# A change to a kernel

A Trainium2 kernel in raw Bass. Each change is traced through the code before it is run; then its result is given, and at the end why.

## The inputs

The reference program's inputs, by name, type and shape:

~~~text
x: float32 [128, 32, 512]
cond_512: float32 [128, 64]
L0_cond_weights: float32 [4, 32, 32, 3]
L0_cond_biases: float32 [4, 32]
L0_cond_mod_w: float32 [4, 32, 64]
L0_cond_mod_b: float32 [4, 32]
L0_ffn_w_gate_up: float32 [2752, 512]
L0_ffn_w_down: float32 [512, 1376]
L1_cond_weights: float32 [4, 32, 32, 3]
L1_cond_biases: float32 [4, 32]
L1_cond_mod_w: float32 [4, 32, 64]
L1_cond_mod_b: float32 [4, 32]
L1_ffn_up: float32 [16, 32, 128]
L1_ffn_down: float32 [16, 128, 32]
L1_ffn_perm: int32 [512]
~~~

## The kernel

This version passes the check below. Parts that the changes do not touch are left out, as marked.

~~~python
from contextlib import ExitStack
import numpy as np
import concourse.bass as bass
from concourse import mybir
F32 = mybir.dt.float32
F32R = mybir.dt.float32r
I32 = mybir.dt.int32
ALU = mybir.AluOpType
ACT = mybir.ActivationFunctionType
BATCH, CH, LEN = 128, 32, 512
P = 128
J = 4
NBLK = LEN // J
STYLE = 64
KT = 3
LAYERS = 4
SCALE = float(1.0 / np.sqrt(CH * KT ** 2))
EPS = 1e-8
BLUR = [0.125, 0.375, 0.375, 0.125]
TB = 16
TOK = TB * CH
TURNS = BATCH // TB
GB = 4
GROUPS = BATCH // GB
SUBS = TB // GB
# ... lines 26 to 33 left out
HEADS, HM = 16, 128
# ... lines 35 to 37 left out
A0, A1, A2, A3, D3, D1, S2, S3 = range(8)
# ... lines 39 to 49 left out
class Sems:
    def __init__(self, ctx, nc, L):
        def sem(name):
            return ctx.enter_context(nc.semaphore(f"{name}_{L}"))
        self.style_in = sem("style_in")
        self.lift_in = sem("lift_in")
        self.net_in = sem("net_in")
        self.vec = sem("vec")
        self.roots = sem("roots")
        self.prods = sem("prods")
        self.net = sem("net")
        self.a4_out = sem("a4_out")
        self.edge_out = sem("edge_out")
        self.piece_in = [sem(f"piece_in{i}") for i in range(4)]
        self.piece_hi = sem("piece_hi")
        self.piece_lo = sem("piece_lo")
# ... lines 66 to 68 left out
        self.res_in = [sem(f"res_in{s}") for s in range(SUBS)]
        self.out_done = [sem(f"out_done{s}") for s in range(SUBS)]
# ... lines 71 to 81 left out
        if L == 0:
# ... lines 83 to 88 left out
            self.ends_kept = sem("ends_kept")
        else:
            self.up_high = sem("up_high")
            self.gathers = sem("gathers")
            self.onehot = sem("onehot")
            self.perm_ready = sem("perm_ready")
            self.t_high = sem("t_high")
            self.t_ready = sem("t_ready")
            self.sum_ready = sem("sum_ready")
            self.y_high = sem("y_high")
            self.y_ready = sem("y_ready")
# ... lines 100 to 107 stand in the diff
        self.g0, self.groups = g0, groups
        self.one_chunks = [(g, 16) for g in range(0, groups, 16)]
        self.v_chunks = [(g, 8) for g in range(0, groups, 8)]
        n1, n3 = len(self.one_chunks), len(self.v_chunks)
        self.before = vec_before
        self.x = self.before + 3
        self.one = self.x + 2 * n1 + 2
# ... lines 115 to 126 left out
def build(nc, d, out):
# ... lines 128 to 134 left out
    V = nc.vector
    with ExitStack() as top:
        def sb(name, shape, dt=F32, c=top):
            return c.enter_context(nc.sbuf_tensor(name, shape, dt))
        bank = [top.enter_context(nc.psum_tensor(f"bank{i}", [P, 512], F32)) for i in range(8)]
        sems = [Sems(top, nc, L) for L in range(2)]
# ... lines 141 to 145 left out
        tab = sb("tab", [P, A3 + 1, BATCH])
# ... lines 147 to 153 left out
        a4t = sb("a4t", [BATCH, CH])
# ... lines 155 to 181 left out
        def by_layer(v):
            return v.rearrange("p (l n) -> p l n", l=LAYERS)
        sj, dj, va = (by_layer(fa[:, n:n + 512]) for n in (0, 512, 1024))
# ... lines 185 to 189 left out
        tab2 = by_layer(fb[:, 1536:2048])
        class Link:
            def __init__(self, eng, vec):
                self.eng, self.vec, self.done = eng, vec, 0
            def __call__(self, ins):
                self.done += 1
                ins.then_inc(self.vec, 1)
                self.eng.wait_ge(self.vec, self.done)
            def at(self, step):
                assert self.done == step, (self.done, step)
# ... lines 200 to 204 left out
        def load_lifts(sp, L):
            S = sems[L]
            for dst, src in ((w2r[:], d["w2r"][L]), (coef[:], d["coef"]), (w4[:], d["w4"][L]),
                             (bias[:], d["bias"][L]), (ident[:], d["ident"]), (lift1, d["lift1"][L]),
                             (lift3a[:], d["lift3a"][L]), (lift3b[:], d["lift3b"][L])):
                sp.dma_start(dst, src).then_inc(S.lift_in, 16)
        N_STYLE, N_LIFT = 4, 8
        def load_a4(q, L, t):
            q.dma_start(a4[:], a4_dram[L].rearrange("b o -> (b o)")[bass.ds(t * TOK, TOK)]
                        .partition_broadcast(KT * CH)).then_inc(sems[L].a4_in, 16)
# ... lines 215 to 221 left out
        def style_products(pe, L, b):
# ... lines 223 to 225 left out
            last.then_inc(sems[L].prods, 1)
        def style_sums(pe, L, b):
            pe.wait_ge(sems[L].vec, STEP_SQ)
# ... lines 229 to 231 left out
            last.then_inc(sems[L].prods, 1)
        def style_flip(pe, L, b):
            pe.wait_ge(sems[L].vec, STEP_TAB)
            pe.wait_ge(sems[L].lift_in, 16 * N_LIFT)
            nc.tensor.transpose(b[:, 0:CH], tab2[0:CH, 0, :], ident[0:CH, 0:CH]).then_inc(sems[L].prods, 1)
# ... lines 237 to 243 stand in the diff
            link(V.tensor_tensor(wsq[:, :, 0, :], wio[:, :, 0, :], wio[:, :, 1, :], ALU.add))
            link(V.tensor_tensor(wsq[:, :, 0, :], wsq[:, :, 0, :], wio[:, :, 2, :], ALU.add))
# ... lines 246 to 279 stand in the diff
                    w = w2r[p0:p0 + m, k, :].unsqueeze(1).to_broadcast([m, TL, CH])
                    f = coef[p0:p0 + m, which, k, :].unsqueeze(2).to_broadcast([m, TL, CH])
                    if k == 0:
                        link(V.tensor_tensor(lift, w, f, ALU.mult))
                    else:
# ... lines 285 to 297 stand in the diff
            hh, st = divmod(n, 3)
            if n > 0:
                pe.wait_ge(S.kept, STEPS * t + n)
# ... lines 301 to 315 left out
        def first_matrix(dve, L, t, hh):
# ... lines 317 to 319 left out
            V.tensor_tensor(r0.rearrange("p (b o) -> p b o", b=HB), w, f, ALU.mult).then_inc(S.seed, 1)
            dve.wait_ge(S.a4_in, 16 * t + 16)
            dve.wait_ge(S.seed, 4 * t + 2 * hh + 1)
            V.tensor_tensor(r0, r0, a4[:, hh * HN:(hh + 1) * HN], ALU.mult).then_inc(S.seed, 1)
# ... lines 324 to 340 left out
        def net_tiles(steps, one, two, ta, bd, e, banks, net_in):
            G = steps.groups
# ... lines 343 to 351 left out
        def net_products(pe, L, T, stage):
            S = sems[L]
            bd, at = T["bd"], T["steps"]
            G = at.groups
# ... lines 356 to 382 left out
            if stage == 5:
# ... lines 384 to 387 left out
                last.then_inc(S.net, 1)
        def net_values(dve, L, T, link, stage):
            S = sems[L]
            at = T["steps"]
            G = at.groups
# ... lines 393 to 401 left out
            def blur(dst, src, n, gain):
# ... lines 403 to 410 left out
            if stage == 0:
# ... lines 412 to 414 left out
                else:
                    dve.wait_ge(sems[0].ends_kept, at.g0 + G)
# ... lines 417 to 421 left out
            if stage == 1:
                for c, (g0, gn) in enumerate(at.one_chunks):
                    dve.wait_ge(S.net, at.p1 + c + 1)
# ... lines 425 to 428 left out
            if stage == 2:
                for c, (g0, gn) in enumerate(at.one_chunks):
                    dve.wait_ge(S.net, at.p2 + 2 * c + 1)
                    evacuate(banks[2 * c], ny[:, g0:g0 + gn, :, 0:17:2], g0, gn, 9, A2, 1)
                    dve.wait_ge(S.net, at.p2 + 2 * c + 2)
                    evacuate(banks[2 * c + 1], ny[:, g0:g0 + gn, :, 1:17:2], g0, gn, 8, A2, 1)
# ... lines 435 to 440 stand in the diff
                link.at(at.z)
            if stage == 3:
                for c, (g0, gn) in enumerate(at.v_chunks):
                    dve.wait_ge(S.net, at.p3 + c + 1)
                    evacuate(banks[c], nv[:, g0:g0 + gn, :, :], g0, gn, NV, A3, 2)
# ... lines 446 to 451 stand in the diff
                dve.wait_ge(S.net, at.p4 + 1)
                src = banks[0][:, 0:SEG * G * J].rearrange("p (s g j) -> p s g j", s=SEG, j=J)
                d3 = tg[:, D3, own].unsqueeze(1).unsqueeze(3).to_broadcast([P, SEG, G, J])
                link(V.tensor_tensor(no, src, d3, ALU.mult))
                link(V.tensor_scalar(no, no, bias[:, 3:4], None, ALU.add))
                link.at(at.o)
            if stage == 5:
                dve.wait_ge(S.net, at.p5 + 1)
# ... lines 460 to 463 left out
        def net_left(pe, L, T, stage):
            at = T["steps"]
            pe.wait_ge(sems[L].vec, (at.x, at.one, at.y, at.v, at.o, at.edge)[stage])
        def store_edges(sp, L, T, stored):
            at = T["steps"]
            sp.wait_ge(sems[L].vec, at.edge)
            G = at.groups
# ... lines 471 to 485 left out
        def load_res(sp, L, t, s, res):
            NR = res.shape[1]
            x_rows = x_of[L].rearrange("b c j n -> (b c) (j n)")
            sp.dma_start(res[:, s % NR, :], x_rows[bass.ds(t * TOK + s * P, P), :]).then_inc(sems[L].res_in[s % NR], 16)
        def store_out(sp, L, t, s, res):
            NR = res.shape[1]
            y_rows = y_of[L].rearrange("b c j n -> (b c) (j n)")
            sp.wait_ge(sems[L].out_ready, SUBS * t + s + 1 + OUT0)
            sp.dma_start(y_rows[bass.ds(t * TOK + s * P, P), :], res[:, s % NR, :]).then_inc(sems[L].out_done[s % NR], 16)
        def reload_res(sp, L, t, s, res):
            NR = res.shape[1]
            if L == 0:
                sp.wait_ge(sems[L].ends_kept, SUBS * t + s + 1)
            sp.wait_ge(sems[L].out_done[s % NR], 16 * (SUBS // NR * t + s // NR + 1))
            load_res(sp, L, *((t, s + NR) if s + NR < SUBS else (t + 1, s + NR - SUBS)), res)
        def sync_turn(sp, L, t, res, edges=None):
# ... lines 502 to 516 left out
        def convolve(pe, L, t, zero_rows=None):
# ... lines 518 to 521 left out
            for g in range(SUBS):
                if g % 2 == 0:
                    pe.wait_ge(S.e_in[g // 2], 16 * E_DMAS * t + 16 * E_DMAS)
                if g == 2 and L == 1 and not (isinstance(t, int) and t == 0):
                    pe.wait_ge(S.out_ready, SUBS * t - SUBS + 2 + OUT0)
# ... lines 527 to 549 left out
        def z_high_parts(act, L, t, z_hi):
            for g in range(SUBS):
                act.wait_ge(sems[L].conv_ready, SUBS * t + g + 1)
                nc.scalar.activation(z_view(z_hi, g), z_bank(g), ACT.Copy).then_inc(sems[L].z_high, 1)
        def z_low_parts(dve, L, t, z_hi, z_lo):
            for g in range(SUBS):
                dve.wait_ge(sems[L].z_high, SUBS * t + g + 1)
                V.tensor_tensor(z_view(z_lo, g), z_bank(g), z_view(z_hi, g).bitcast(F32),
                                ALU.subtract).then_inc(sems[L].z_ready, 1)
        def add_residual(dve, L, t, res, banks, end=None):
            S = sems[L]
            NR = res.shape[1]
            for s in range(SUBS):
                dve.wait_ge(S.acc_ready, SUBS * t + s + 1)
                if end is not None and s >= 2:
                    dve.wait_ge(S.res_end_in, 16)
                    V.tensor_tensor(end[:, s % 2, :], banks[s][:, :], end[:, s % 2, :], ALU.add).then_inc(S.out_ready, 1)
                    continue
                dve.wait_ge(S.res_in[s % NR], 16 * (SUBS // NR * t + s // NR + 1))
                V.tensor_tensor(res[:, s % NR, :], banks[s][:, :], res[:, s % NR, :], ALU.add).then_inc(S.out_ready, 1)
        with ExitStack() as ctx:
            S, N = sems
            with ExitStack() as second:
                up = sb("up", [3 * CH, HEADS, HM], F32R, second)
                up_part = sb("up_part", [3 * CH, HEADS, HM], F32R, second)
                stage = sb("stage", [3 * CH, HEADS, HM], F32, second)
# ... lines 576 to 581 stand in the diff
                bd_1 = sb("bd_1", [P, LAYERS * KT * P], F32, second)
# ... lines 583 to 589 stand in the diff
            dn_lo = sb("dn_lo", [P, NF, LEN], F32R, ctx)
            hid = sb("hid", [P, 2, TOK], F32, ctx)
            res = sb("res0", [P, 2, TOK], F32, ctx)
            with ExitStack() as pre:
# ... lines 594 to 597 left out
                T = net_tiles(NetSteps(0, GROUPS, STEP_STYLED, 0), before_rows[:], two, ta, bd, e,
# ... lines 599 to 602 left out
            z_hi = sb("z_hi_0", [P, J, TOK], F32R, ctx)
            z_lo = sb("z_lo_0", [P, J, TOK], F32R, ctx)
# ... lines 605 to 608 left out
            cuts = [(j, a, min(a + 512, 2 * FF)) for j in range(J) for a in range(0, 2 * FF, 512)]
            pieces = [(d["gu"][j, :, a:b], gu_hi[:, j, a:b], gu_lo[:, j, a:b]) for j, a, b in cuts]
            N_GU = len(pieces)
            pieces += [(d["dn"][i0:i0 + m, :], dn_hi[0:m, i, :], dn_lo[0:m, i, :])
# ... lines 613 to 622 stand in the diff
                           *(middle[:, a:b] for a, b in zip(spots, spots[1:])),
                           before_rows[:, 0:LAYERS * KT * P], mid_e[0:GROUPS // 2 * J, :],
                           {1: pair(5)[0:1], 2: pair(6), 3: pair(8), 4: pair(9)[0:1], 5: pair(9)[1:2]}, 16)
            def bridge_banks(c, n):
                a, b = pair(c + 1)
                return (a, b) if n != 1 else (b, a)
            with nc.Block() as block:
                @block.sync
                def _(sp):
# ... lines 632 to 635 left out
                    sp.dma_start(T["bd"], d["bd"][0]).then_inc(S.net_in, 16)
                    sp.wait_ge(S.vec, STEP_A4)
                    sp.dma_start(a4_dram[0], a4t[:]).then_inc(S.a4_out, 16)
# ... lines 639 to 641 left out
                    sp.wait_ge(S.vec, STEP_STYLED)
# ... lines 643 to 649 left out
                    sp.wait_ge(S.piece_lo, len(pieces))
# ... lines 651 to 655 left out
                    sp.wait_ge(S.conv_ready, SUBS * TURNS)
                    load_styles(sp, 1)
                    load_lifts(sp, 1)
                    sp.dma_start(T1["bd"], d["bd"][1]).then_inc(N.net_in, 16)
                    sp.wait_ge(N.vec, STEP_A4)
                    sp.dma_start(a4_dram[1], a4t[:]).then_inc(N.a4_out, 16)
                    sp.wait_ge(N.a4_out, 16)
# ... lines 663 to 666 left out
                    sp.wait_ge(N.kept, 3)
                    spread(sp, 1, 0)
                    sp.wait_ge(S.second_ready, NF * TURNS)
# ... lines 670 to 672 left out
                    sp.wait_ge(N.kept, 6)
# ... lines 674 to 677 left out
                def _(pool):
                    for i, (src, hi, lo) in enumerate(pieces):
                        if i == 2:
                            nc.gpsimd.memset(taps_e[:, 0:J - 1, :], 0.0).then_inc(zeroed, 1)
                            nc.gpsimd.memset(taps_e[:, 2 * J + 1:3 * J, :], 0.0).then_inc(zeroed, 1)
                        raw = places[i % 4][0:hi.shape[0], 0:hi.shape[1]]
                        pool.wait_ge(S.piece_hi, i + 1)
                        nc.gpsimd.tensor_tensor(lo, raw, hi.bitcast(F32), ALU.subtract).then_inc(S.piece_lo, 1)
                    def keep_ends(t, s, tile):
                        pool.wait_ge(S.out_ready, SUBS * t + s + 1 + OUT0)
                        tile = tile[:, s % 2, :].rearrange("p (j n) -> p n j", j=J)
                        ends = xe1[:, bass.ds(t * SUBS + s, 1), :, :]
                        for e, n0 in ((0, 0), (1, NBLK - 2)):
                            last = nc.gpsimd.tensor_copy(ends[:, 0, e, :].rearrange("p (n j) -> p n j", j=J),
                                                         tile[:, n0:n0 + 2, :])
                        last.then_inc(S.ends_kept, 1)
                    with pool.Fori(0, TURNS - 1) as t:
                        for s in range(SUBS):
# ... lines 696 to 701 stand in the diff
                        i0, m = FCH[c]
                        if c >= 2:
                            pe.wait_ge(S.mul_done, NF * t + c - 1)
# ... lines 705 to 723 left out
                        if c < NF - 1:
                            last.then_inc(S.down_done, 1)
                    def bridge(t, c, place):
# ... lines 727 to 732 stand in the diff
                            net_products(pe, 1, T1, n)
                        if kind == "step":
                            step(pe, 1, 0, n, bridge_banks(c, n))
# ... lines 736 to 742 stand in the diff
                                pe.wait_ge(N.kept, n + 1)
                    def turn(t, more):
                        pe.wait_ge(S.out_ready, SUBS * t + OUT0)
                        if more:
                            step(pe, 0, t + 1, 0, (bank[4], bank[5]))
                        pe.wait_ge(S.z_ready, SUBS * t + SUBS)
# ... lines 749 to 777 left out
                    first = (bank[4], bank[5])
# ... lines 779 to 794 left out
                    pe.wait_ge(S.piece_lo, len(pieces))
# ... lines 796 to 799 left out
                def _(act):
                    def load_piece(i):
                        src, hi, lo = pieces[i]
                        act.dma_start(places[i % 4][0:hi.shape[0], 0:hi.shape[1]], src).then_inc(S.piece_in[i % 4], 16)
                    for i in range(4):
                        load_piece(i)
                    act.wait_ge(pick_in, 16)
                    nc.scalar.activation(pick[:], pick_raw, ACT.Copy).then_inc(pick_ready, 1)
                    style_root(act, 0)
                    for i, (src, hi, lo) in enumerate(pieces):
                        act.wait_ge(S.piece_in[i % 4], 16 * (i // 4 + 1))
                        nc.scalar.activation(hi, places[i % 4][0:hi.shape[0], 0:hi.shape[1]],
                                             ACT.Copy).then_inc(S.piece_hi, 1)
                        if i >= 1 and i + 3 < len(pieces):
                            act.wait_ge(S.piece_lo, i)
                            load_piece(i + 3)
                    act.wait_ge(zeroed, 1)
                    nc.scalar.activation(zero_rows, taps_e[CH:CH + 2 * SEG, 0, :], ACT.Copy).then_inc(zeros_ready, 1)
                    def turn(t, more):
                        if more:
                            act.wait_ge(S.seed, 4 * t + 4)
                            load_a4(act, 0, t + 1)
                        z_high_parts(act, 0, t, z_hi)
                        for c in range(NF):
                            m = FCH[c][1]
                            act.wait_ge(S.first_ready, NF * t + c + 1)
                            if c >= 2:
                                act.wait_ge(S.hid_ready, NF * t + c - 1)
                            nc.scalar.activation(hid[0:m, c % 2, :], pair(c)[0][0:m, :], ACT.Silu).then_inc(S.act_done, 1)
                            if not more and c == 2:
                                style_root(act, 1)
                    with act.Fori(0, TURNS - 1) as t:
                        turn(t, True)
                    turn(TURNS - 1, False)
                    act.wait_ge(S.second_ready, NF * TURNS)
                    for dst, src in ((prow_i[:], d["perm_row"].partition_broadcast(P)), (pcol_i[:], d["perm_col"]),
                                     (posrow[:], d["pos_row"].partition_broadcast(P)), (poscol[:], d["pos_col"])):
                        act.dma_start(dst, src).then_inc(N.piece_in[1], 16)
# ... lines 838 to 853 stand in the diff
                    net_values(dve, 0, T, link, 1)
                    keep(dve, 0, 0, 2, first)
# ... lines 856 to 879 stand in the diff
                            dve.wait_ge(S.down_done, (NF - 1) * t + c - 1)
                        V.tensor_copy(hid_hi[0:m, k, :], hid[0:m, k, :]).then_inc(S.high_done, 1)
                        dve.wait_ge(S.high_done, NF * t + c + 1)
                        V.tensor_tensor(hid_lo[0:m, k, :], hid[0:m, k, :], hid_hi[0:m, k, :].bitcast(F32),
                                        ALU.subtract).then_inc(S.hid_ready, 1)
                    def turn(t, more):
# ... lines 886 to 890 left out
                        for c in range(NF):
# ... lines 892 to 896 left out
                            V.tensor_tensor(hid[0:m, c % 2, :], hid[0:m, c % 2, :], pair(c)[1][0:m, :],
                                            ALU.mult).then_inc(S.mul_done, 1)
                            dve.wait_ge(S.mul_done, NF * t + c + 1)
                            hidden(t, c, m)
                            other = pair(c + 1)
                            if more and 1 <= c < STEPS:
                                keep(dve, 0, t + 1, c, other)
                            if not more:
                                bridge(c, 1)
                        add_residual(dve, 0, t, res, bank[4:8], None if more else res_end)
# ... lines 907 to 912 stand in the diff
            res = sb("res1", [P, SUBS, TOK], F32, ctx)
            wide = (GROUPS // 2) * SEG
# ... lines 915 to 922 stand in the diff
            tp = sb("tp", [3 * CH, NH, TOK], F32R, ctx)
            warm = sb("warm", [P, 1], F32, ctx)
            y_hi = sb("y_hi", [P, J, TOK], F32R, ctx)
            y_lo = sb("y_lo", [P, J, TOK], F32R, ctx)
            cbanks = (bank[6], bank[7])
            T2 = net_tiles(NetSteps(GROUPS // 2, GROUPS // 2, T1["steps"].edge, T1["steps"].p_end),
                           one, two, ta, bd_1[:], e, {1: cbanks[1:2], 2: cbanks, 3: cbanks, 4: cbanks[1:2],
                                                 5: cbanks[0:1]}, 32)
            NET_AT = {1: 1, 5: 2, 11: 3, 14: 4, 15: 5}
            STEP_AT_FIRST = {2: 1, 4: 2, 7: 3, 10: 4, 13: 5}
            obanks = (bank[0], bank[1], bank[6], bank[7])
            with nc.Block() as block:
                @block.sync
                def _(sp):
                    for s in range(2):
                        sp.wait_ge(B.out_done[s], 16 * (2 * TURNS))
                    for s in range(SUBS):
                        load_res(sp, 1, 0, s, res)
                    sync_turn(sp, 1, 0, res, T2)
                    with sp.Fori(1, TURNS - 1) as t:
                        sync_turn(sp, 1, t, res)
                    for s in range(SUBS):
# ... lines 945 to 965 stand in the diff
                        if q >= 2:
                            pe.wait_ge(S.t_ready, HEADS * t + HPQ * (q - 1))
                        dst = bank[q % 2][:, :]
                        for j in range(J):
                            w = gather[:, j, P * q:P * (q + 1)]
                            MM(dst, w, z_hi[:, j, :], start=(j == 0), stop=False)
                            last = MM(dst, w, z_lo[:, j, :], start=False, stop=(j == J - 1))
                        last.then_inc(S.perm_ready, 1)
                    def head_up(t, h):
                        pe.wait_ge(S.t_ready, HEADS * t + h + 1)
                        if h >= 2:
                            pe.wait_ge(S.act_done, HEADS * t + h - 1)
                        MM(bank[2 + h % 2][:, :], up[:, h, :], tp[:, h % NH, :],
                           start=True, stop=True).then_inc(S.first_ready, 1)
                    def heads_down(t, q):
                        pe.wait_ge(S.act_done, HEADS * t + HPQ * (q + 1))
# ... lines 982 to 998 left out
                    def turn(t, more, first=False):
                        pe.wait_ge(S.out_ready, SUBS * t + OUT0)
                        if more and not first:
                            step(pe, 1, t + 1, 0, cbanks)
                        pe.wait_ge(S.z_ready, SUBS * t + SUBS)
                        if first:
                            pe.wait_ge(S.gathers, 1 + J)
# ... lines 1006 to 1009 left out
                        if first:
                            pe.wait_ge(S.up_high, 4)
                            pe.wait_ge(S.piece_lo, 4)
                            pe.wait_ge(S.piece_in[2], 16)
                        for h in range(HEADS):
# ... lines 1015 to 1027 left out
                            if first and h == HEADS - 2:
                                pe.wait_ge(S.onehot, 1 + J)
# ... lines 1030 to 1047 left out
                def split_high(act, t, h):
# ... lines 1049 to 1051 left out
                    if h >= NH:
                        act.wait_ge(S.first_ready, HEADS * t + h - NH + 1)
                    if h % 2 == 0:
                        nc.scalar.activation(tp[2 * CH:3 * CH, h % NH, :], src, ACT.Copy)
                    nc.scalar.activation(tp[0:CH, h % NH, :], src, ACT.Copy).then_inc(S.t_high, 1)
                def split_low(dve, t, h):
                    src = bank[h // HPQ % 2][CH * (h % HPQ):CH * (h % HPQ + 1), :]
                    high = tp[0:CH, h % NH, :].bitcast(F32)
                    dve.wait_ge(S.t_high, HEADS * t + h + 1)
                    last = V.tensor_tensor(tp[CH:2 * CH, h % NH, :], src, high, ALU.subtract)
                    if h % 2 == 1:
                        last = V.tensor_copy(tp[2 * CH:3 * CH, h % NH, :], high)
                    last.then_inc(S.t_ready, 1)
                @block.scalar
# ... lines 1066 to 1086 stand in the diff
                            if h < HEADS:
                                act.wait_ge(S.first_ready, HEADS * t + h + 1)
                                if h >= NH:
                                    act.wait_ge(S.sum_ready, J * t + h // HPQ - 1)
                                nc.scalar.activation(hid[:, h % NH, :], bank[2 + h % 2][:, :], ACT.Gelu).then_inc(S.act_done, 1)
                            if h + HPQ < HEADS:
                                split_high(act, t, h + HPQ)
                            if h >= 5 and h % 4 == 1:
                                q = (h - 5) // 4
                                act.wait_ge(S.sum_ready, J * t + q + 1)
                                nc.scalar.activation(y_hi[:, q, :], bank[4 + q % 2][:, :], ACT.Copy).then_inc(S.y_high, 1)
                    turn(0, True, True)
                    with act.Fori(1, TURNS - 1) as t:
                        turn(t, True)
                    turn(TURNS - 1, False)
                @block.vector
                def _(dve):
                    link = Link(dve, S.vec)
                    for s in range(2):
# ... lines 1106 to 1120 stand in the diff
                        if more and not first:
                            keep(dve, 1, t + 1, 0, cbanks)
                        for h in range(HPQ):
                            split_low(dve, t, h)
                        if first:
                            keep(dve, 1, t + 1, 0, cbanks)
                        for h in range(HEADS + 2):
                            steps = STEP_AT_FIRST if first else STEP_AT
                            if more and h in steps:
# ... lines 1130 to 1135 stand in the diff
                                q = (h - 5) // 4
                                dve.wait_ge(S.y_high, J * t + q + 1)
                                V.tensor_tensor(y_lo[:, q, :], bank[4 + q % 2][:, :], y_hi[:, q, :].bitcast(F32),
                                                ALU.subtract).then_inc(S.y_ready, 1)
                        add_residual(dve, 1, t, res, obanks)
                    turn(0, True, True)
                    with dve.Fori(1, TURNS - 1) as t:
                        turn(t, True)
                    turn(TURNS - 1, False)
def layouts(x, cond_512, w, perm, L1_ffn_up, L1_ffn_down, L0_ffn_w_gate_up, L0_ffn_w_down):
# ... lines 1146 to 1199 left out
    a["up"] = np.tile(L1_ffn_up.transpose(1, 0, 2), (3, 1, 1))
# ... lines 1201 to 1228 left out
~~~

## The check

Each version is built for the chip and then run in the instruction-level simulator with its race detector on. The run must end, and the outputs must be finite and agree with the reference within bounds. A version can fail by a data race, a semaphore race, a deadlock, NaN or inf, wrong values, a read of memory that it has not written, or a refusal by the build. The simulator fills memory that was never written with NaN and refuses most reads of bytes that still belong to an earlier tile.

## Change 1, to the kernel above

~~~diff
--- before.py
+++ after.py
@@ -100,8 +100,7 @@
 OUT0 = 1
 E_DMAS = J * J
 STEPS = 6
-STEP_SQ, STEP_SUMS, STEP_TAB, STEP_A4 = 11, 12, 25, 26
-STEP_LIFT = 36
+STEP_STYLES, STEP_SQ, STEP_LIFT, STEP_SUMS, STEP_TAB, STEP_A4 = 10, 11, 21, 22, 35, 36
 STEP_STYLED = 47
 class NetSteps:
     def __init__(self, g0, groups, vec_before, net_before):
@@ -237,7 +236,7 @@
         def style_root(act, L):
             act.wait_ge(sems[L].vec, STEP_SUMS)
             nc.scalar.activation(dj, va, ACT.Sqrt).then_inc(sems[L].roots, 1)
-        def style_factors_1(dve, L, link, b):
+        def style_weights(dve, L, link):
             S = sems[L]
             dve.wait_ge(S.style_in, 16 * N_STYLE)
             link(V.tensor_tensor(wio, wio, wio, ALU.mult))
@@ -246,34 +245,16 @@
             link(V.tensor_copy(wsq[:, :, 1, :], wsq[:, :, 0, :]))
             link(V.tensor_copy(wsq[:, :, 2:4, :], wsq[:, :, 0:2, :]))
             link(V.tensor_scalar(modb[:], modb[:], SCALE, None, ALU.mult))
+        def styles(dve, L, link, b):
+            S = sems[L]
             dve.wait_ge(S.prods, 1)
             for l in range(LAYERS):
                 link(V.tensor_scalar(sj[:, l, :], b[:, l * BATCH:(l + 1) * BATCH], SCALE,
                                      modb[:, l:l + 1], ALU.mult, ALU.add))
             link(V.tensor_tensor(sq, sj[0:CH], sj[0:CH], ALU.mult))
             link.at(STEP_SQ)
-        def style_factors_2(dve, L, link, b):
-            S = sems[L]
-            dve.wait_ge(S.prods, 2)
-            link(V.tensor_scalar(va, by_layer(b[:, :]), EPS, None, ALU.add))
-            link.at(STEP_SUMS)
-            dve.wait_ge(S.roots, 1)
-            link(V.reciprocal(dj, dj))
-            link(V.tensor_tensor(va, va, dj, ALU.mult))
-            link(V.tensor_tensor(va, va, dj, ALU.mult))
-            link(V.tensor_scalar(va, va, -0.5, 1.5, ALU.mult, ALU.add))
-            link(V.tensor_tensor(dj, dj, va, ALU.mult))
-            for to, x, y in ((A1, dj[:, 0], dj[:, 1]), (A2, sj[:, 1], sj[:, 2]), (A3, dj[:, 2], sj[:, 3])):
-                link(V.tensor_tensor(tab[:, to, :], x, y, ALU.mult))
-            for to, x in ((A0, sj[:, 0]), (D3, dj[:, 3]), (D1, dj[:, 1]), (S2, sj[:, 2]), (S3, sj[:, 3])):
-                link(V.tensor_copy(tab[:, to, :] if to <= A3 else tab2[:, to - D3, :], x))
-            link.at(STEP_TAB)
-        def style_factors_3(dve, L, link, b):
-            S = sems[L]
-            dve.wait_ge(S.prods, 3)
-            link(V.tensor_copy(a4t[:], b[:, 0:CH]))
-            link.at(STEP_A4)
-            dve.wait_ge(S.lift_in, 16 * N_LIFT)
+        def second_lifts(dve, L, link):
+            dve.wait_ge(sems[L].lift_in, 16 * N_LIFT)
             for lift, which, p0, m in ((lift2a[:], 0, 0, P), (lift2b, 1, 3 * CH, CH)):
                 t = h1a[p0:p0 + m, 0:TL * CH].rearrange("p (a b) -> p a b", a=TL)
                 for k in range(KT):
@@ -285,13 +266,35 @@
                         link(V.tensor_tensor(t, w, f, ALU.mult))
                         link(V.tensor_tensor(lift, lift, t, ALU.add))
             link.at(STEP_LIFT)
-        def style_factors_4(dve, L, link):
+        def sums_of_squares(dve, L, link, b):
+            dve.wait_ge(sems[L].prods, 2)
+            link(V.tensor_scalar(va, by_layer(b[:, :]), EPS, None, ALU.add))
+            link.at(STEP_SUMS)
+        def demodulation(dve, L, link):
+            dve.wait_ge(sems[L].roots, 1)
+            link(V.reciprocal(dj, dj))
+            link(V.tensor_tensor(va, va, dj, ALU.mult))
+            link(V.tensor_tensor(va, va, dj, ALU.mult))
+            link(V.tensor_scalar(va, va, -0.5, 1.5, ALU.mult, ALU.add))
+            link(V.tensor_tensor(dj, dj, va, ALU.mult))
+        def factor_tables(dve, L, link):
+            for to, x, y in ((A1, dj[:, 0], dj[:, 1]), (A2, sj[:, 1], sj[:, 2]), (A3, dj[:, 2], sj[:, 3])):
+                link(V.tensor_tensor(tab[:, to, :], x, y, ALU.mult))
+            for to, x in ((A0, sj[:, 0]), (D3, dj[:, 3]), (D1, dj[:, 1]), (S2, sj[:, 2]), (S3, sj[:, 3])):
+                link(V.tensor_copy(tab[:, to, :] if to <= A3 else tab2[:, to - D3, :], x))
+            link.at(STEP_TAB)
+        def last_factors(dve, L, link, b):
+            dve.wait_ge(sems[L].prods, 3)
+            link(V.tensor_copy(a4t[:], b[:, 0:CH]))
+            link.at(STEP_A4)
+        def group_factors(dve, L, link):
             for r in range(GB):
                 q = slice(CH * r, CH * (r + 1))
                 link(V.tensor_copy(tg[q, 0:D3, :], tab[q, :, r::GB]))
                 link(V.tensor_copy(tg[q, D3:NTAB, :], tab2[q, :, r::GB]))
             for n, f in enumerate((D1, S2, S3)):
                 link(V.tensor_scalar(bt[:, n, :], tg[:, f, :], bias[:, n:n + 1], None, ALU.mult))
+            link.at(STEP_STYLED)
         def step(pe, L, t, n, banks):
             S = sems[L]
             a, b = banks
@@ -435,6 +438,7 @@
                 link(V.memset(ny[:, :, 0, 0:4], 0.0))
                 link(V.memset(ny[:, :, 1, 13:17], 0.0))
                 link.at(at.y)
+            if stage == "blur 2":
                 blur(nz, ny, NZ, 2.0)
                 link(V.memset(nz[:, :, 0, 0:3], 0.0))
                 link(V.memset(nz[:, :, 1, 11:14], 0.0))
@@ -446,6 +450,7 @@
                 link(V.memset(nv[:, :, 0, 0:2], 0.0))
                 link(V.memset(nv[:, :, 1, 10:12], 0.0))
                 link.at(at.v)
+            if stage == "blur 3":
                 blur(nvb, nv, NVB, 1.0)
                 link.at(at.vb)
             if stage == 4:
@@ -576,6 +581,8 @@
                 hd = sb("hd", [HM, HEADS, CH], F32, second)
                 gather = sb("gather", [P, J, LEN], F32R, second)
                 scatter = sb("scatter", [P, J, LEN], F32R, second)
+                z_hi_1 = sb("z_hi_1", [P, J, TOK], F32R, second)
+                z_lo_1 = sb("z_lo_1", [P, J, TOK], F32R, second)
                 prow_i = sb("prow_i", [P, LEN], I32, second)
                 prow = sb("prow", [P, LEN], F32, second)
                 posrow = sb("posrow", [P, LEN], F32, second)
@@ -583,7 +590,8 @@
                 pcol_i = sb("pcol_i", [P, J], I32, second)
                 pcol = sb("pcol", [P, J], F32, second)
                 poscol = sb("poscol", [P, J], F32, second)
-                second_bytes = 4 * (3 * HEADS * HM + HEADS * CH + 2 * J * LEN + 3 * LEN + LAYERS * KT * P) + 3 * 64
+                second_bytes = 4 * (3 * HEADS * HM + HEADS * CH + 2 * J * LEN + 2 * J * TOK + 3 * LEN
+                                    + LAYERS * KT * P) + 3 * 64
             gu_hi = sb("gu_hi", [P, J, 2 * FF], F32R, ctx)
             gu_lo = sb("gu_lo", [P, J, 2 * FF], F32R, ctx)
             dn_hi = sb("dn_hi", [P, NF, LEN], F32R, ctx)
@@ -613,10 +621,10 @@
                        for i, (i0, m) in enumerate(FCH)]
             def pair(c):
                 return bank[2 * (c % 2)], bank[2 * (c % 2) + 1]
-            BRIDGE = {1: {1: ("style", 0)}, 2: {1: ("style", 1)}, 3: {1: ("style", 2)}, 4: {1: ("net", 1)},
-                      5: {0: ("net", 2)}, 6: {0: ("step", 0), 1: ("step", 1)}, 7: {0: ("net", 3)},
-                      8: {0: ("net", 4), 1: ("net", 5)}, 9: {0: ("step", 2), 1: ("step", 3)},
-                      10: {0: ("step", 4), 1: ("step", 5)}}
+            BRIDGE = {1: {1: ("style", 0)}, 2: {0: ("style", 1)}, 3: {1: ("style", 2)}, 4: {1: ("net", 1)},
+                      5: {0: ("net", 2)}, 6: {0: ("step", 0), 1: ("step", 1)},
+                      7: {0: ("net", 3), 1: ("step", 2)}, 8: {0: ("net", 4), 1: ("net", 5)},
+                      9: {0: ("step", 3), 1: ("step", 4)}, 10: {1: ("step", 5)}}
             NT = (GROUPS // 2) * SEG
             spots = np.cumsum([0, NT * NY, NT * NZ, NT * NZ]).tolist()
             T1 = net_tiles(NetSteps(0, GROUPS // 2, STEP_STYLED, 0),
@@ -696,6 +704,20 @@
                             keep_ends(t, s, res)
                     for s in range(SUBS):
                         keep_ends(TURNS - 1, s, res if s < 2 else res_end)
+                    pool.wait_ge(S.ends_kept, SUBS * TURNS)
+                    G = nc.gpsimd
+                    for i in range(4):
+                        h = slice(4 * i, 4 * i + 4)
+                        pool.wait_ge(N.piece_hi, i + 1)
+                        low = slice(2 * CH, 3 * CH)
+                        G.tensor_tensor(up[low, h, :], stage[low, h, :], up_part[low, h, :].bitcast(F32),
+                                        ALU.subtract).then_inc(N.piece_lo, 1)
+                    pool.wait_ge(N.piece_in[1], 16 * 4)
+                    pool.wait_ge(N.piece_lo, 4)
+                    G.tensor_copy(pcol[:], pcol_i[:]).then_inc(N.onehot, 1)
+                    pool.wait_ge(N.onehot, 1)
+                    for j in range(J):
+                        G.tensor_scalar(scatter[:, j, :], posrow[:], pcol[:, j:j + 1], None, ALU.is_equal).then_inc(N.onehot, 1)
                 @block.tensor
                 def _(pe):
                     def gate_up(t, c, between=None):
@@ -727,6 +749,8 @@
                         kind, n = BRIDGE.get(c, {}).get(place, (None, 0))
                         if kind is not None:
                             pe.wait_ge(S.mul_done, NF * t + c)
+                        if (kind, n) == ("step", 2):
+                            net_left(pe, 1, T1, 3)
                         if kind == "style":
                             (style_products, style_sums, style_flip)[n](pe, 1, pair(c + 1)[0])
                         if kind == "net":
@@ -736,7 +760,7 @@
                     def bridge_left(c):
                         for kind, n in BRIDGE.get(c, {}).values():
                             if kind == "style":
-                                pe.wait_ge(N.vec, (STEP_SQ, STEP_SUMS, STEP_A4)[n])
+                                pe.wait_ge(N.vec, (STEP_STYLES, STEP_SUMS, STEP_A4)[n])
                             if kind == "net":
                                 net_left(pe, 1, T1, n)
                             if kind == "step":
@@ -838,16 +862,27 @@
                     act.dma_start(stage[:], d["up"]).then_inc(N.piece_in[0], 16)
                     act.dma_start(bd_1[:], d["bd"][1]).then_inc(N.net_in, 16)
                     act.dma_start(hd[:], d["hd"]).then_inc(N.piece_in[2], 16)
+                    act.wait_ge(N.piece_in[0], 16)
+                    for i in range(4):
+                        h = slice(4 * i, 4 * i + 4)
+                        nc.scalar.activation(up_part[2 * CH:3 * CH, h, :], stage[2 * CH:3 * CH, h, :],
+                                             ACT.Copy).then_inc(N.piece_hi, 1)
+                        nc.scalar.activation(up[0:2 * CH, h, :], stage[0:2 * CH, h, :], ACT.Copy).then_inc(N.up_high, 1)
+                    z_high_parts(act, 1, 0, z_hi_1)
                 @block.vector
                 def _(dve):
                     link = Link(dve, S.vec)
-                    style_factors_1(dve, 0, link, bank[0])
-                    style_factors_2(dve, 0, link, bank[1])
-                    style_factors_3(dve, 0, link, bank[2])
+                    style_weights(dve, 0, link)
+                    styles(dve, 0, link, bank[0])
+                    second_lifts(dve, 0, link)
+                    sums_of_squares(dve, 0, link, bank[1])
+                    demodulation(dve, 0, link)
+                    factor_tables(dve, 0, link)
+                    last_factors(dve, 0, link, bank[2])
                     first = (bank[4], bank[5])
                     dve.engine_nop().then_inc(S.out_ready, OUT0)
                     first_matrix(dve, 0, 0, 0)
-                    style_factors_4(dve, 0, link)
+                    group_factors(dve, 0, link)
                     keep(dve, 0, 0, 0, first)
                     net_values(dve, 0, T, link, 0)
                     keep(dve, 0, 0, 1, first)
@@ -856,24 +891,39 @@
                     keep(dve, 0, 0, 3, first)
                     keep(dve, 0, 0, 4, first)
                     net_values(dve, 0, T, link, 2)
+                    net_values(dve, 0, T, link, "blur 2")
                     keep(dve, 0, 0, 5, first)
-                    for n in range(3, 6):
+                    for n in (3, "blur 3", 4, 5):
                         net_values(dve, 0, T, link, n)
                     next_link = Link(dve, N.vec)
                     def bridge(c, place):
+                        b = pair(c + 1)[0]
+                        if (c, place) == (0, 1):
+                            style_weights(dve, 1, next_link)
+                        if (c, place) == (1, 1):
+                            styles(dve, 1, next_link, b)
+                            second_lifts(dve, 1, next_link)
+                        if (c, place) == (2, 0):
+                            sums_of_squares(dve, 1, next_link, b)
+                        if (c, place) == (2, 1):
+                            demodulation(dve, 1, next_link)
+                        if (c, place) == (3, 0):
+                            factor_tables(dve, 1, next_link)
+                        if (c, place) == (3, 1):
+                            last_factors(dve, 1, next_link, b)
+                            group_factors(dve, 1, next_link)
+                            net_values(dve, 1, T1, next_link, 0)
+                        if (c, place) == (5, 1):
+                            net_values(dve, 1, T1, next_link, "blur 2")
                         kind, n = BRIDGE.get(c, {}).get(place, (None, 0))
-                        if kind == "style":
-                            (style_factors_1, style_factors_2, style_factors_3)[n](
-                                dve, 1, next_link, pair(c + 1)[0])
-                            if n == 2:
-                                style_factors_4(dve, 1, next_link)
-                                net_values(dve, 1, T1, next_link, 0)
                         if kind == "net":
                             net_values(dve, 1, T1, next_link, n)
                         if kind == "step":
                             if n == 0:
                                 first_matrix(dve, 1, 0, 0)
                             keep(dve, 1, 0, n, bridge_banks(c, n))
+                        if (c, place) == (7, 1):
+                            net_values(dve, 1, T1, next_link, "blur 3")
                     def hidden(t, c, m):
                         k = c % 2
                         if c >= 2:
@@ -907,6 +957,12 @@
                     with dve.Fori(0, TURNS - 1) as t:
                         turn(t, True)
                     turn(TURNS - 1, False)
+                    dve.wait_ge(N.piece_in[1], 16 * 4)
+                    V.tensor_copy(prow[:], prow_i[:]).then_inc(N.gathers, 1)
+                    dve.wait_ge(N.gathers, 1)
+                    for j in range(J):
+                        V.tensor_scalar(gather[:, j, :], prow[:], poscol[:, j:j + 1], None, ALU.is_equal).then_inc(N.gathers, 1)
+                    z_low_parts(dve, 1, 0, z_hi_1, z_lo_1)
         with ExitStack() as ctx:
             B, S = sems
             sb("second_tiles", [P, second_bytes // 4], F32, ctx)
@@ -915,8 +971,7 @@
             one, two, ta = (sb(f"net_{n}_1", [P, w], F32, ctx)[:] for n, w in
                             (("one", wide * NY), ("two", wide * NZ), ("ta", wide * NZ)))
             e = sb("net_e_1", [GROUPS // 2 * J, 2 * SEG * P], F32R, ctx)[:]
-            z_hi = sb("z_hi_1", [P, J, TOK], F32R, ctx)
-            z_lo = sb("z_lo_1", [P, J, TOK], F32R, ctx)
+            z_hi, z_lo = z_hi_1, z_lo_1
             NH = 2 * HPQ
             STEP_AT = {0: 1, 2: 2, 5: 3, 8: 4, 12: 5}
             hid = sb("hid1", [P, NH, TOK], F32, ctx)
@@ -945,21 +1000,6 @@
                         store_out(sp, 1, TURNS - 1, s, res)
                     for s in range(SUBS):
                         sp.wait_ge(S.out_done[s], 16 * TURNS)
-                @block.gpsimd
-                def _(pool):
-                    G = nc.gpsimd
-                    for i in range(4):
-                        h = slice(4 * i, 4 * i + 4)
-                        pool.wait_ge(S.piece_hi, i + 1)
-                        low = slice(2 * CH, 3 * CH)
-                        G.tensor_tensor(up[low, h, :], stage[low, h, :], up_part[low, h, :].bitcast(F32),
-                                        ALU.subtract).then_inc(S.piece_lo, 1)
-                    pool.wait_ge(S.piece_in[1], 16 * 4)
-                    pool.wait_ge(S.piece_lo, 4)
-                    G.tensor_copy(pcol[:], pcol_i[:]).then_inc(S.onehot, 1)
-                    pool.wait_ge(S.onehot, 1)
-                    for j in range(J):
-                        G.tensor_scalar(scatter[:, j, :], posrow[:], pcol[:, j:j + 1], None, ALU.is_equal).then_inc(S.onehot, 1)
                 @block.tensor
                 def _(pe):
                     def permute(t, q):
@@ -1066,21 +1106,13 @@
                 def _(act):
                     for s in range(2):
                         act.wait_ge(B.out_done[s], 16 * (2 * TURNS))
-                    def split_up():
-                        act.wait_ge(S.piece_in[0], 16)
-                        for i in range(4):
-                            h = slice(4 * i, 4 * i + 4)
-                            nc.scalar.activation(up_part[2 * CH:3 * CH, h, :], stage[2 * CH:3 * CH, h, :],
-                                                 ACT.Copy).then_inc(S.piece_hi, 1)
-                            nc.scalar.activation(up[0:2 * CH, h, :], stage[0:2 * CH, h, :], ACT.Copy).then_inc(S.up_high, 1)
                     def turn(t, more, first=False):
                         if more:
                             act.wait_ge(S.seed, 4 * t + 4)
                             load_a4(act, 1, t + 1)
                         nc.scalar.activation(warm[:], bias[:, 0:1], ACT.Gelu)
-                        z_high_parts(act, 1, t, z_hi)
-                        if first:
-                            split_up()
+                        if not first:
+                            z_high_parts(act, 1, t, z_hi)
                         for h in range(HPQ):
                             split_high(act, t, h)
                         for h in range(HEADS + 2):
@@ -1106,15 +1138,11 @@
                         dve.wait_ge(B.out_done[s], 16 * (2 * TURNS))
                     link.done = T1["steps"].edge
                     dve.engine_nop().then_inc(S.out_ready, OUT0)
-                    dve.wait_ge(S.piece_in[1], 16 * 4)
-                    V.tensor_copy(prow[:], prow_i[:]).then_inc(S.gathers, 1)
-                    dve.wait_ge(S.gathers, 1)
-                    for j in range(J):
-                        V.tensor_scalar(gather[:, j, :], prow[:], poscol[:, j:j + 1], None, ALU.is_equal).then_inc(S.gathers, 1)
                     def turn(t, more, first=False):
                         if more and not first:
                             first_matrix(dve, 1, t + 1, 0)
-                        z_low_parts(dve, 1, t, z_hi, z_lo)
+                        if not first:
+                            z_low_parts(dve, 1, t, z_hi, z_lo)
                         if first:
                             first_matrix(dve, 1, t + 1, 0)
                             net_values(dve, 1, T2, link, 0)
@@ -1130,6 +1158,8 @@
                                 keep(dve, 1, t + 1, steps[h], cbanks)
                             if first and h in NET_AT:
                                 net_values(dve, 1, T2, link, NET_AT[h])
+                                if NET_AT[h] in (2, 3):
+                                    net_values(dve, 1, T2, link, f"blur {NET_AT[h]}")
                             if h + HPQ < HEADS:
                                 split_low(dve, t, h + HPQ)
                             if h >= 5 and h % 4 == 1:
~~~

### Trace

1. Hunks in order.
   - Constants: STEP_STYLES, STEP_LIFT, STEP_SUMS, STEP_TAB, STEP_A4 get new values.
   - The style functions are split into eight. `second_lifts` moves before `sums_of_squares`, touching `lift2a`, `lift2b` and the scratch `h1a`.
   - `net_values`: "blur 2" and "blur 3" become their own stages.
   - SBUF: `z_hi_1`, `z_lo_1` join `second`, and `second_bytes` grows.
   - BRIDGE: style 1 moves to (2,0), steps 2 to 5 move.
   - Block 0 pool gains the `up` low part and `scatter`. PE gains `net_left(…3)` before step 2 and waits STEP_STYLES. ACT gains the `up` split and `z_high_parts(act, 1, 0, z_hi_1)`.
   - Block 0 DVE gets the new bridge, `gather` and `z_low_parts`.
   - Block 1 loses the same work. T2 gets the blur calls.

2. Step counts. `style_weights` has six links: one square, two adds, two copies, `modb`. `styles` adds four, giving 10 = STEP_STYLES, then `sq` gives 11. The lifts took 26 to 36 before, ten links, so 21. `va` gives 22. `demodulation` has five (27), and the tables three plus five (35). `a4t` gives 36. `group_factors` has 8 + 3, giving 47 = STEP_STYLED. Every `link.at` holds, and `style_root`, `style_sums` and `style_flip` wait for 22, 11 and 35, the values that publish `va`, `sq` and the tables.

3. Does `second_lifts` overwrite something still wanted? It now runs while `sj` is live and PE may read `wsq` and `sq`. It writes `h1a[p0:p0 + m, 0:TL * CH]` and the two lifts. `sj`, `dj`, `va` lie in `fa[:, 0:1536]` and `tab2` in `fb[:, 1536:2048]`. The lines that place `h1a`, `fa`, `wsq` and `lift2b` are left out. The old order kept `tab2` alive across the same scratch writes, which clears `tab2` only. The printed lines show no overlap and cannot exclude one, so this stays a residual risk. Its inputs are covered by `dve.wait_ge(sems[L].lift_in, 16 * N_LIFT)`; for layer 1, SP issues those loads after `conv_ready` 32, which depends on nothing in the bridge.

4. Style banks in the bridge.
   - c=1, place 1: PE writes `pair(2)[0]` = bank 0; DVE reads the same bank in `styles`. `bridge_left(1)` now waits for 10, not 11. Link 11 reads only `sj`, so bank 0 is free at 10.
   - c=2, place 0: PE waits `mul_done` NF*t+2, so the product of c=1 has left banks 2 and 3. It writes `pair(3)[0]` = bank 2; DVE reads `pair(3)[0]` at (2,0). `bridge_left(2)` waits 22.
   - c=3, place 1: bank 0 on both sides, left at 36.
   
   Could PE, DVE and ACT block each other? DVE at (2,0) waits `prods` 2, whose PE side needs vec 11 and the product of c=1, both earlier on DVE. ACT issues Silu(2) and then waits for vec 22, which DVE reaches at (2,0). DVE at (2,1) waits `roots`. That needs Silu(2) and so gate_up(2), already ahead of the root. The exact calls of PE's `bridge` are left out, but no printed edge closes a cycle; place 0 already served net 2 at (5,0).

5. Factors between waits. ACT reads `va` and writes `dj` after 22; DVE's next touch of either is `V.reciprocal(dj, dj)` behind `roots`. Between them DVE only does the product and `hidden`. `style_flip` waits for 35, reached at (3,0), before PE's (3,1) can be needed by `last_factors`. Closed.

6. Net stages. For T1: net 2 at (5,0) ends at `at.y`, "blur 2" at (5,1) ends at `at.z`, net 3 at (7,0) starts from there. "blur 3" at (7,1) ends at `at.vb`, net 4 at (8,0) follows. Nothing else uses `next_link` between. The layer 0 list runs 2, "blur 2", then 3, "blur 3", 4, 5. T2 calls the blur directly after stages 2 and 3. A string stage reaches lines 393 to 401, left out; stage 0 is already absent from the bank dictionary and is accepted, so an absent key is plausibly harmless.

7. Steps. At c=7 net 3 uses `pair(8)` and step 2 uses `bridge_banks(7, 2)` = `pair(8)`, both banks 0 and 1. Would step 2 overwrite unread net sums? `net_left(pe, 1, T1, 3)` waits for `at.v`, which follows all the evacuations. DVE gets there at (7,0), before its `keep` at (7,1). c=8: net 4 and net 5 use banks 2 and 3. c=9: steps 3 and 4 in banks 0 and 1; step 4 waits `kept` 4. c=10: step 5 in `pair(11)`, banks 2 and 3. PE order 0,1,2,3,4,5 equals DVE's `keep` order, and each c is closed by `kept` n+1. SP's `N.kept` 3 is merely reached earlier.

8. Space and aliasing. The `second` stack closes before `gu_hi`, so its tensors share addresses with the layer 0 weights. New size: 4*(6144+512+4096+4096+1536+1536)+192 = 71872 bytes. BRIDGE reaches c=10, so NF is at least 11. With chunks of at most 128 rows (they land in 128 partitions), FF exceeds 1280, and `gu_hi` plus `gu_lo` take over 4*2*1280*4*2 = 81920 bytes. So does `z_lo_1` reach `hid`, `res0` or `dn_hi`? No: it ends below 71872, inside the two gate-up tensors. In block 1 the placeholder grows by 16384 and the two z tensors of 8192 leave, so the total is unchanged. Tiles there shift, but each engine with SBUF writes begins by waiting `B.out_done`.

9. Are the gate-up weights dead when the new writers start? ACT: its new lines stand after `act.wait_ge(S.second_ready, NF * TURNS)`. Pool: `N.piece_hi` and `N.piece_in[1]` are raised only by work issued after that wait. DVE: `prow` and `gather` wait `N.piece_in[1]` 64, four DMAs, full counts as the Trainium skill's DMA page demands. `z_lo_1` waits `z_high`. The name `second_ready` counts gate-up completions per chunk as far as printed; its incrementing line is left out.

10. Does layer 1's first convolution exist in block 0? `z_high_parts` waits `N.conv_ready` 1 to 4. If `convolve(pe, 1, 0)` stood only in block 1, ACT would hang at block 0's end. The call lies in left-out lines. SP's `spread(sp, 1, 0)` in block 0 and the exemption for `t == 0` in `convolve` do not speak against a block 0 call. No printed line contradicts it.

11. Reads of the moved results. ACT reads `z_bank(g)` then DVE reads it after `z_high` g+1, so the two engines are kept off one bank, which the Trainium skill's PSUM page treats as an error even for two reads. In block 1 PE still waits `z_ready` 4, `gathers` 5, `up_high` 4, `piece_lo` 4 and `onehot` 5; all are raised in block 0 on layer 1's semaphores, once each. `if not first` removes the duplicates, so turn 1 still counts from 4. Removing block 1's pool body leaves no wait without its increment.

12. Pool legality. It touches only SBUF. Consecutive instructions that depend on one another have a wait (`onehot` 1), and `scatter` reads `pcol` on its own partitions. The pool's wait for `ends_kept` 32 follows its own increments. Closed.

13. Weighing. No fault follows from the printed lines. The riskiest new access is the write of `z_hi_1` over former gate-up weights, closed by `act.wait_ge(S.second_ready, NF * TURNS)`. The open points are the place of `h1a` (step 3) and of the first convolution (step 10). The forecast is a pass.

Verdict before the run: it passes the check (chance of passing: 73 in 100).

### Result

The version passed the check.

## Why change 1 passed

A near version failed with a data race:

~~~text
RaceCondition: Serialization hazard (Pool instruction with Q7 core 4 reading SBUF partitions 64-79 then Pool instruction with Q7 core 0 reading SBUF partitions 64-79): the earlier instruction is Pool instruction #106 and engine Pool is only synchronized with Pool instructions through #98 when the current instruction issues; two Q7 cores both reading, or both writing, the same 16 SBUF partitions at the same time can corrupt data and hang the Pool engine (seen on trn2 hardware). Make the Pool engine wait for the earlier instruction's completion before it issues the current one.
Earlier instruction:
[cut]
~~~

From that version to this one:

~~~diff
--- before.py
+++ after.py
@@ -705,4 +705,5 @@
                     for s in range(SUBS):
                         keep_ends(TURNS - 1, s, res if s < 2 else res_end)
+                    pool.wait_ge(S.ends_kept, SUBS * TURNS)
                     G = nc.gpsimd
                     for i in range(4):
~~~

The risky place is the hand-over on Pool inside block 0. `keep_ends` copies `tile[:, n0:n0 + 2, :]`, an operand starting at partition 0, so core 4 reads partitions 64-79. The next Pool work is `G.tensor_tensor(up[low, h, :], stage[low, h, :], ...)` with `low = slice(2 * CH, 3 * CH)`, starting at partition 64. Cores are counted from the operand's start, so core 0 reads partitions 64-79. The two share no data, yet two cores may read the same 16 partitions at once.

The near version lacks only `pool.wait_ge(S.ends_kept, SUBS * TURNS)`. Its message names exactly core 4 then core 0 on 64-79, with Pool synchronized only through #98 while the earlier instruction is #106. That #106 is a last `keep_ends` copy is likely; the message's excerpt is cut before naming it. `pool.wait_ge(N.piece_hi, i + 1)` orders Pool behind ACT, not behind its own copies.

With the wait, 4 * 8 = 32 increments must arrive. Each hangs on the second copy of a `keep_ends` call, so the last copies are complete first. Going back to start 0, `pool.wait_ge(N.piece_lo, 4)` stands before the `pcol` copy. In the kernel before the change the split stood in the next block's `@block.gpsimd`, likely separated by the block's end. The deciding rule comes from the message; the GPSIMD page supports it only in saying that consecutive Pool instructions are no barrier between cores.

On a chip. No chip run of this version is shown, and a pass in the simulator leaves that open.

The trace in hindsight. The forecast was right. Step 12 came nearest: it looked at the `ends_kept` 32 wait but asked only whether it can be met, and checked only instructions "that depend on one another". The real pair is independent, so what the wait prevents was never found. Step 13 named another access as riskiest.

Step 1 is false in "steps 2 to 5 move": step 5 stands at `c` = 10, place 1 both before and after, and only steps 2, 3 and 4 move. Step 8 does not prove "With chunks of at most 128 rows ... FF exceeds 1280": a cap of 128 rows alone bounds FF from above, so 81920 bytes is not established; the lines giving FF are left out. Its 71872 bytes and the 16384 exchange recount correctly.

Steps 3, 4, 6, 9 and 10 leaned on left-out lines. The pass settles, in the simulator, the doubts on `h1a`, the place of the first convolution and the string stages.

To carry over. When Pool work is moved behind other Pool work in one block, compare the start partitions of the operands even if they share no data: where the start changes and both instructions read, or both write, the same partitions, look for a wait or an explicit drain that covers the earlier instruction's completion.
